# A change to a kernel

A Trainium2 kernel in raw Bass. Each change is traced through the code before it is run; then its result is given, and at the end why.

## The inputs

From the reference program:

~~~python
kernel_name = 'mk_adj_resnorm_d4_adj_r2_d38b7b'
~~~

The reference program's inputs, by name, type and shape:

~~~text
x: float32 [4096, 128]
adj: float32 [4096, 4096]
L0_gnn_W1: float32 [128, 128]
L0_gnn_b1: float32 [128]
L0_gnn_W2: float32 [128, 128]
L0_gnn_b2: float32 [128]
L1_gnn_Wq: float32 [128, 128]
L1_gnn_bq: float32 [128]
L1_gnn_Wk: float32 [128, 128]
L1_gnn_bk: float32 [128]
L1_gnn_Wv: float32 [128, 128]
L1_gnn_bv: float32 [128]
L1_gnn_Ws: float32 [128, 128]
L1_gnn_bs: float32 [128]
L1_gnn_Wb: float32 [384, 1]
L2_gnn_W: float32 [128, 128]
L2_gnn_b: float32 [128]
L3_gnn_d_list: float32 [3, 4096]
L3_gnn_weight: float32 [128, 128]
L3_gnn_filt: float32 [3, 4096]
L3_gnn_bias: float32 [128]
~~~

## The kernel

This version passes the check below. Parts that the changes do not touch are left out, as marked.

~~~python
from contextlib import ExitStack
import concourse.bass as bass
from concourse import mybir
from concourse.alu_op_type import AluOpType as ALU
ds = bass.ds
N, F, P = 4096, 128, 128
NB = N // P
CH = 512
BPC = CH // P
NCH = N // CH
TQ = 4
TC = NB // TQ
K_NEAR = 4
HEADS, C = 4, 32
JD = 3
LN_EPS = 1e-5
SPLIT = 64.0
MASKED = -1e30
# ... lines 19 to 28 stand in the diff
        self.eng, self.sem, self.base, self.turn, self.n = eng, sem, 0, None, 0
    def link(self, ins):
        self.n += 1
        ins.then_inc(self.sem, 1)
        self.eng.wait_ge(self.sem, self.value())
    def value(self):
        if self.turn is None:
            return self.base + self.n
        i, first, per_turn = self.turn
        return i * per_turn + (self.base + self.n - first * per_turn)
    def enter(self, i, first, per_turn):
        self.base, self.n, self.turn = self.base + self.n, 0, (i, first, per_turn)
# ... lines 41 to 44 left out
def graph_layers_kernel(nc, x, adj, W1, b1, W2, b2, Wq, bq, Wk, bk, Wv, bv, Ws, bs, Wb, Wh, bh,
# ... lines 46 to 48 left out
    X_AX = mybir.AxisListType.X
# ... lines 50 to 52 left out
    with ctx:
        def sb(name, shape, dt=f32):
            return ctx.enter_context(nc.sbuf_tensor(name, shape, dt))
        def sem(name):
            return ctx.enter_context(nc.semaphore(name))
        RES = TQ - 1
        xres = sb("xres", [P, NB * F])
# ... lines 60 to 62 left out
        adj_rows = sb("adj_rows", [P, N])
        maskb = sb("maskb", [P, 2, N], bf16)
        yT_sb = sb("yT_sb", [P, 2, CH])
        ident = sb("ident", [P, P])
# ... lines 67 to 69 left out
        wq4 = sb("wq4", [P, HEADS, 4, C])
        wk4 = sb("wk4", [P, HEADS, 4, C])
        bq4 = sb("bq4", [P, HEADS])
        bk4 = sb("bk4", [P, HEADS])
        bias_sb = sb("bias_sb", [P, 6, F])
        wb_sb = sb("wb_sb", [P, 3 * F])
# ... lines 76 to 105 left out
        gat = adj_rows[:, 0:2 * K_NEAR * F].rearrange("p (s n f) -> p s n f", s=2, n=K_NEAR)
        near_u = adj_rows[:, 2 * CH:4 * CH].rearrange("p (b f) -> p b f", f=F)
        e_tx = sb("e_tx", [P, 2 * CH])
        e_t, e_exp = e_tx[:, 0:CH], e_tx[:, CH:2 * CH]
        e_cq = sb("e_cq", [P, 2 * CH])
        e_c, e_q = e_cq[:, 0:CH], e_cq[:, CH:2 * CH]
# ... lines 112 to 114 left out
        oc = sb("oc", [P, 2, CH])
        xst = sb("xst", [P, 2, F])
        xTst = sb("xTst", [P, 2, P])
# ... lines 118 to 125 stand in the diff
        den4 = sb("den4", [P, HEADS])
        rden4 = sb("rden4", [P, HEADS])
        oTs = sb("oTs", [P, HEADS, P])
        cat = e_tx[:, 0:6 * F].rearrange("p (s n) -> p s n", s=2)
        cat_t = oc[:, 0, 0:3 * F]
        gate_z = sb("gate_z", [P, 1])
        gate_e = sb("gate_e", [P, 1])
        gate_b = sb("gate_b", [P, 1])
        att = sb("att", [P, F])
        xr_new = oc[:, 1, 0:F]
        o_sum = oc[:, 1, F:2 * F]
        st6 = sb("st6", [P, 6])
        mv = sb("mv", [P, 2])
        a_std = sb("a_std", [P, 1])
        a_rstd = sb("a_rstd", [P, 1])
        PS = ctx.enter_context(nc.psum_tensor("PS", [P, 8 * CH], f32))
        def bank(b):
            return PS[:, b * CH:(b + 1) * CH]
# ... lines 144 to 152 left out
        kst = R2[:, :].bitcast(f16).rearrange("p (h n) -> p h n", h=HEADS)
        key_rows = [tiles[:, 2, :], tiles[:, 3, :]]
        att_w = [tiles[:, h, :] for h in range(HEADS)]
        V = XA
        W_1, W_2, W_H, W_F, W_Q, W_K, W_V, W_S = (w_sb[:, i, :] for i in range(8))
        B_1, B_2, B_H, B_F, B_V, B_S = (bias_sb[:, i, :] for i in range(6))
# ... lines 159 to 164 left out
        def over_features(vec, n=BPC, f=F):
            return vec.unsqueeze(2).to_broadcast([P, n, f])
# ... lines 167 to 216 left out
        k_stacked = sem("k_stacked")
        mask_rows_in = sem("mask_rows_in")
        mask_ready = sem("mask_ready")
        xst_ready = sem("xst_ready")
        xT_turned = sem("xT_turned")
        xT_copied = sem("xT_copied")
        xr_ready = sem("xr_ready")
        xr_taken = sem("xr_taken")
        q_ready = sem("q_ready")
        q_halved = sem("q_halved")
        q_stacked = sem("q_stacked")
        s_ready = sem("s_ready")
        s_taken = sem("s_taken")
        max_ready = sem("max_ready")
        exp_done = sem("exp_done")
        pt_ready = sem("pt_ready")
        pt_by_act = sem("pt_by_act")
        pt_by_dve = sem("pt_by_dve")
        o_ready = sem("o_ready")
        o_copied = sem("o_copied")
        o_turned = sem("o_turned")
        gate_in = sem("gate_in")
        gate_exp = sem("gate_exp")
        avar_ready = sem("avar_ready")
        astd_ready = sem("astd_ready")
        att_done = sem("att_done")
        passed = sem("passed")
        act_link = sem("act_link")
# ... lines 245 to 264 left out
        def apart(eng):
            eng.sem_inc(passed, 1)
        block = ctx.enter_context(nc.Block())
        @block.sync
        def _(sp):
# ... lines 270 to 272 left out
            def load_rows(j, q):
                src = adj[ds(j * CH, CH), q * TC * P:(q + 1) * TC * P]
# ... lines 275 to 288 left out
            def load_tile(j, q):
                sp.dma_start(tiles16[:, q, :, :, :].rearrange("p a c n -> p (a c n)"),
                             adjT[ds((j * TQ + q) * P, P), :]).then_inc(tile_in[q], 16)
            def slot_free(k, j, q):
                if q < RES:
                    sp.wait_ge(tile_used[q], j + (loads_before(k, q) - (1 if is_kept(k, q) else 0)))
                else:
                    sp.wait_ge(y_ready, j + NCH * k)
# ... lines 297 to 302 left out
            sp.wait_ge(bank_turned, (NCH * TQ - 1) * TC)
            sp.wait_ge(rows_summed, NCH * TQ - 1)
            sp.wait_ge(adjT_out[0], 16)
            load_tile(0, 0)
            sp.wait_ge(bank_turned, NCH * TQ * TC)
            sp.wait_ge(rows_summed, NCH * TQ)
            sp.wait_ge(adjT_out[1], 16)
            load_tile(0, 1)
            for i in range(2):
                sp.wait_ge(adjT_out[i], 16 * NCH * TQ // 2)
                load_tile(0, 2 + i)
            load_rest(K_AGG1)
            for q in range(TQ):
                slot_free(K_AGG2, 0, q)
                if q >= 2:
                    sp.wait_ge(near_found, NB)
                load_tile(0, q)
            load_rest(K_AGG2)
            def load_mask_rows(b):
                sp.dma_start(adj_rows[:, :], adj[ds(b * P, P), :]).then_inc(mask_rows_in, 16)
            sp.wait_ge(att_done, 1)
            load_mask_rows(0)
            with sp.Fori(1, NB) as b:
                sp.wait_ge(mask_ready, b)
                apart(sp)
                load_mask_rows(b)
            def keep_tile(q):
                sp.dma_start(kept[q].rearrange("p a c n -> p (a c n)"), adjT[q * P:(q + 1) * P, :])\
# ... lines 331 to 337 stand in the diff
            for k in (K_HOP1, K_HOP2, K_FRM1, K_FRM2):
                slot_free(k, 0, RES)
                load_tile(0, RES)
                load_rest(k)
            for s in range(2):
                sp.wait_ge(out_stored[s], 16 * NCH // 2)
        @block.gpsimd
        def _(pool):
            pool.memset(ident[:, :], 0.0).then_inc(made, 1)
            pool.wait_ge(made, 1)
            pool.affine_select(out=ident[:, :], in_=ident[:, :], compare_op=ALU.not_equal, fill=1.0,
                               base=0, pattern=[[-1, P]], channel_multiplier=1).then_inc(made, 1)
            fills = [(eps_ln, LN_EPS), (zero1, 0.0), (neg_half, -0.5 * SPLIT ** 2), (ones3, 1.0)]
            fills += [(lo_q[C * r:C * (r + 1)], -1.0 if r >= 2 else 0.0) for r in range(4)]
            fills += [(lo_k[C * r:C * (r + 1)], -1.0 if r % 2 else 0.0) for r in range(4)]
# ... lines 353 to 356 left out
            def gather(b, s):
# ... lines 358 to 360 left out
                apart(pool)
# ... lines 362 to 371 left out
                    pool.wait_ge(u_ready, b - 1)
                    pool.wait_ge(rows_gathered[s], i * (16 * K_NEAR))
                    gather(b, s)
# ... lines 375 to 386 stand in the diff
            pe.wait_ge(fs_summed, 1)
            pe.transpose(PS[:, 0:NB], frm_t[:, 0, :], ident[0:NB, 0:NB]).then_inc(fs_turned, 1)
            pe.wait_ge(deg_ready, 1)
            def turn_tile(j, q, first):
                pe.wait_ge(rows_in[q % 2], j * 32 + 16 * (q // 2 + 1))
                for c in range(TC):
                    if not first:
                        pe.wait_ge(bank_split, j * (TQ * TC) + ((q - 1) * TC + c + 1))
                    for b in range(BPC):
                        src = tiles[:, q % 2, (b * TC + c) * P:(b * TC + c + 1) * P]
                        ins = pe.transpose(PS[:, c * CH + b * P:c * CH + (b + 1) * P], src, ident[:, :])
                    ins.then_inc(bank_turned, 1)
            def turn_chunk(j, first):
                for q in range(TQ):
                    turn_tile(j, q, first and q == 0)
# ... lines 402 to 405 left out
            def product(k):
                X = operand_of[k]
                first_c = NCH * k
                def quarter(j, s, q, head):
# ... lines 410 to 418 left out
                    for c in range(TC):
# ... lines 420 to 424 left out
                        ins = pe.matmul(bank(s), x_lo, t_hi, start=False,
                                        stop=(m == NB - 1 and k != K_AGG2), skip_group_check=True)
                    if q == RES:
                        if k != K_AGG2:
                            ins.then_inc(y_ready, 1)
# ... lines 430 to 480 left out
            def keys(b, first):
                z_hi, z_lo = (part[:, ds(b * P, P)] for part in zT)
                for g in range(NG):
                    if not first:
                        pe.wait_ge(keys_copied, b * NG + (g + 1 - NG))
                    for h in range(GRP // CH):
# ... lines 487 to 491 left out
                        ins = pe.matmul(PS[:, o:o + CH], ones3[:, :], sq3[:, o:o + CH], start=False,
                                        stop=True)
                    ins.then_inc(keys_ready, 1)
# ... lines 495 to 497 left out
            pe.wait_ge(keys_copied, NB * NG)
            product(K_AGG2)
            def kv_chunk(j, s, first):
                pe.wait_ge(kx_staged, j + 1)
                for b in range(BPC):
                    ins = pe.transpose(bank(4 + s)[:, b * P:(b + 1) * P], oc[:, s, b * P:(b + 1) * P],
                                       ident[:, :])
                ins.then_inc(kx_turned, 1)
# ... lines 506 to 508 left out
                for b in range(BPC):
                    ins = pe.matmul(bank(6 + s)[:, b * P:(b + 1) * P], yT_sb[:, s, b * P:(b + 1) * P],
                                    W_V, start=True, stop=True)
                ins.then_inc(v_ready, 1)
                for h in range(HEADS):
                    if not (first and s == 0):
                        pe.wait_ge(k_halved, j * HEADS + (h + 1 - HEADS))
                    pe.matmul(bank(h), wk4[:, h, :, :].rearrange("p r c -> p (r c)"), yT_sb[:, s, :],
                              start=True, stop=True).then_inc(k_ready, 1)
            pe.wait_ge(att_done, 1)
            kv_chunk(0, 0, True)
            kv_chunk(1, 1, True)
            with pe.Fori(1, NCH // 2) as i:
                kv_chunk(i * 2, 0, False)
# ... lines 523 to 615 stand in the diff
            with pe.Fori(1, NB // 2 - 1) as i:
                for s in range(2):
                    for h in range(HEADS):
                        phase(i * 2 + s, s, h, True, True, True)
# ... lines 620 to 626 stand in the diff
        @block.scalar
        def _(act):
            chain = Count(act, act_link)
            act.wait_ge(made, N_MADE)
            def store_tile(t, q):
                act.wait_ge(bank_split, t * TC + TC)
                act.dma_start(adjT[ds(t * P, P), :],
                              tiles16[:, 2 + q % 2, :, :, :].rearrange("p a c n -> p (a c n)"))\
                    .then_inc(adjT_out[q % 2], 16)
            def copy_tile(j, q, first, fresh):
                if not fresh:
                    act.wait_ge(adjT_out[q % 2], j * 32 + 16 * (q // 2))
                for c in range(TC):
                    act.wait_ge(bank_turned, j * (TQ * TC) + (q * TC + c + 1))
                    act.activation(tiles16[:, 2 + q % 2, 0, c, :], bank(c), ACT.Copy, scale=SPLIT)\
# ... lines 642 to 651 left out
            act.activation(deg[:, :], rowsum[:, :], ACT.Sqrt, bias=zero1[:, :]).then_inc(deg_root, 1)
            def product(k):
                first_c = NCH * k
                def chunk(j, s, n_ln, n_sw):
# ... lines 656 to 658 left out
                    if k == K_AGG1:
# ... lines 660 to 665 left out
                        act.sem_inc(zT_ready, 1)
# ... lines 667 to 670 left out
                    if k in (K_AGG2, K_HOP2, K_FRM2):
                        act.wait_ge(var_ready, j + (n_ln + 1))
                        act.activation(e_std[:, :], e_var[:, :], ACT.Sqrt, scale=1.0 / F,
                                       bias=eps_ln[:, :]).then_inc(std_ready, 1)
# ... lines 675 to 684 left out
            def keys(b, s, first):
                if not first:
                    act.wait_ge(near_found, b - 1)
                for g in range(NG):
                    act.wait_ge(keys_ready, b * NG + (g + 1))
                    act.activation(key_rows[s][:, g * GRP:(g + 1) * GRP], PS[:, g * GRP:(g + 1) * GRP],
                                   ACT.Copy).then_inc(keys_copied, 1)
# ... lines 692 to 699 left out
            act.activation(near_t[:, :], near_s[:, :], ACT.Sqrt, bias=zero1[:, :]).then_inc(s_near, 1)
# ... lines 701 to 704 left out
            act.activation(deg[:, :], rdeg2[:, :], ACT.Sqrt, bias=zero1[:, :]).then_inc(deg2_root, 1)
# ... lines 706 to 709 left out
            def kv_chunk(j, s, first):
                act.wait_ge(kx_turned, j + 1)
                if not first:
                    act.wait_ge(k_ready, j * HEADS - HEADS)
                act.activation(yT_sb[:, s, :], bank(4 + s), ACT.Copy).then_inc(kx_copied, 1)
                for h in range(HEADS):
                    r = h % 2
# ... lines 717 to 723 stand in the diff
                                   scale=SPLIT)\
                        .then_inc(k_halved, 1)
            khi = maskb[:, 0, 0:2 * CH].bitcast(f16).rearrange("p (r n) -> p r n", r=2)
            kv_chunk(0, 0, True)
            kv_chunk(1, 1, True)
# ... lines 729 to 744 stand in the diff
                    ins = act.activation(q_hi[:, hh, :], src, ACT.Identity, bias=bq4[:, h:h + 1],
                                   scale=SPLIT)
                ins.then_inc(q_halved, 1)
            def exponentials(v, s, h, i):
                if i == 0:
                    act.wait_ge(max_ready, v + 1)
                w = att_w[h][:, i * EXP:(i + 1) * EXP]
                act.activation(w, w, ACT.Exp, bias=nbias[:, h:h + 1], scale=ATT_SCALE / SPLIT ** 2,
# ... lines 753 to 762 stand in the diff
                act.activation(gate_e[:, :], gate_z[:, :], ACT.Exp, scale=-1.0, bias=zero1[:, :])\
                    .then_inc(gate_exp, 1)
            def root(b):
                act.wait_ge(avar_ready, b + 1)
                act.activation(a_std[:, :], mv[:, 1:2], ACT.Sqrt, bias=eps_ln[:, :]).then_inc(astd_ready, 1)
# ... lines 768 to 793 stand in the diff
                for h in range(HEADS):
                    phase(s, s, h, s > 0, True)
            with act.Fori(1, NB // 2 - 1) as i:
                for s in range(2):
                    for h in range(HEADS):
                        phase(i * 2 + s, s, h, True, True)
# ... lines 800 to 806 stand in the diff
                product(k)
        @block.vector
        def _(dve):
            chain = Count(dve, dve_link)
            link = chain.link
            dve.wait_ge(consts_in, N_CONSTS)
            dve.wait_ge(made, N_MADE)
            link(dve.tensor_tensor(frm_t[:, :, :], frm[:, 0, :, :], frm[:, 1, :, :], ALU.mult))
            link(dve.tensor_tensor(frm_t[:, :, :], frm_t[:, :, :], frm[:, 0, :, :], ALU.mult))
            link(dve.tensor_tensor(frm_t[:, 0, :], frm_t[:, 0, :], frm_t[:, 1, :], ALU.add))
            dve.tensor_tensor(frm_t[:, 0, :], frm_t[:, 0, :], frm_t[:, 2, :], ALU.add).then_inc(fs_summed, 1)
            for h in range(HEADS):
                for w4, w in ((wq4, W_Q), (wk4, W_K)):
                    link(dve.tensor_copy(w4[:, h, :, :], w[:, C * h:C * (h + 1)].unsqueeze(1)
# ... lines 821 to 824 left out
            dve.tensor_copy(fscale[:, :], PS[:, 0:NB]).then_inc(deg_ready, 1)
# ... lines 826 to 831 left out
            def sum_rows(j, q):
                dve.wait_ge(rows_in[q % 2], j * 32 + 16 * (q // 2 + 1))
                dve.tensor_reduce(rs_part[:, q, ds(j * BPC, BPC)],
                                  tiles[:, q % 2, :].rearrange("p (b m) -> p b m", b=BPC),
                                  X_AX, ALU.add).then_inc(rows_summed, 1)
# ... lines 837 to 845 left out
            def split(k, j, src):
                hi, lo = (part[:, ds(j * CH, CH)] for part in operand_of[k])
                link(dve.tensor_scalar(hi, src, SPLIT, None, ALU.mult))
                dve.scalar_tensor_tensor(lo, src, SPLIT, hi, ALU.mult, ALU.subtract).then_inc(x_ready[k], 1)
# ... lines 850 to 974 left out
            def search(b, s):
                dve.wait_ge(keys_copied, b * NG + NG)
# ... lines 977 to 991 left out
            dve.tensor_scalar(near_s[:, :], near_s[:, :], 0.0, 1e-10, ALU.max, ALU.add).then_inc(d_near, 1)
            dve.wait_ge(s_near, 2)
            link(dve.tensor_reduce(rdeg2[:, :], ns, X_AX, ALU.add))
            dve.tensor_tensor(rdeg2[:, :], rdeg2[:, :], rowsum[:, :], ALU.add).then_inc(deg2_ready, 1)
            link(dve.tensor_scalar(near_s[:, :], near_s[:, :], SPLIT ** 2, None, ALU.mult))
            dve.wait_ge(deg2_root, 1)
            link(dve.reciprocal(rdeg2[:, :], deg[:, :]))
            scale_x(K_AGG2, rdeg2)
            product(K_AGG2)
            khi = maskb[:, 0, 0:2 * CH].bitcast(f16).rearrange("p (r n) -> p r n", r=2)
            def stage_chunk(j, s):
                dve.tensor_copy(oc[:, s, :], xres[:, ds(j * CH, CH)]).then_inc(kx_staged, 1)
            def kv_chunk(j, s, nxt):
                if nxt:
# ... lines 1006 to 1008 left out
                dve.tensor_tensor(by_block(V[:, ds(j * CH, CH)]), by_block(bank(6 + s)), over_blocks(B_V),
                                  ALU.add).then_inc(v_taken, 1)
# ... lines 1011 to 1017 stand in the diff
                kv_chunk(i * 2, 0, True)
                kv_chunk(i * 2 + 1, 1, True)
# ... lines 1020 to 1039 stand in the diff
            def stack_queries(b, s, pr):
# ... lines 1041 to 1129 stand in the diff
            chain.leave(NB // 2 - 2)
# ... lines 1131 to 1139 stand in the diff
            for k in (K_HOP1, K_HOP2, K_FRM1, K_FRM2):
                product(k)
_INS = ['x', 'adj', 'L0_gnn_W1', 'L0_gnn_b1', 'L0_gnn_W2', 'L0_gnn_b2', 'L1_gnn_Wq', 'L1_gnn_bq',
# ... lines 1143 to 1163 left out
~~~

## The check

Each version is built for the chip and then run in the instruction-level simulator with its race detector on. The run must end, and the outputs must be finite and agree with the reference within bounds. A version can fail by a data race, a semaphore race, a deadlock, NaN or inf, wrong values, a read of memory that it has not written, or a refusal by the build. The simulator fills memory that was never written with NaN and refuses most reads of bytes that still belong to an earlier tile.

## Change 1, to the kernel above

~~~diff
--- before.py
+++ after.py
@@ -19,10 +19,13 @@
 ATT_SCALE = 1.0 / float(C) ** 0.5
 GRP = 1024
 NG = N // GRP
-EXP = 2048
+EXP = 1024
 STEPS = NB // 4
-ACT_STEPS = [0, 1, 3, 4, 6, 7]
-DVE_STEPS = [t for t in range(STEPS) if t not in ACT_STEPS]
+DVE_STEPS = [1, 4, 6]
+ACT_STEPS = [t for t in range(STEPS) if t not in DVE_STEPS]
+S_RING = 2
+T_RING = 4
+LAG = 3
 K_AGG1, K_AGG2, K_HOP1, K_HOP2, K_FRM1, K_FRM2 = range(6)
 class Count:
     def __init__(self, eng, sem):
@@ -118,8 +121,8 @@
         q_full = sb("q_full", [P, 2, P])
         q_hi = sb("q_hi", [P, 2, P], f16)
         qst = sb("qst", [P, 2, HEADS, P], f16)
-        pts = e_cq[:, :].rearrange("p (s n) -> p s n", s=2)
-        mx_part = sb("mx_part", [P, NG])
+        pts = [e_c, e_q, yT_sb[:, 0, :], yT_sb[:, 1, :]]
+        mx_part = sb("mx_part", [P, STEPS])
         mx4 = sb("mx4", [P, 2, HEADS])
         nbias = sb("nbias", [P, HEADS])
         den = sb("den", [P, 2, HEADS, N // EXP])
@@ -331,7 +334,7 @@
                     .then_inc(kept_in[q], 16)
             sp.wait_ge(mask_ready, NB)
             keep_tile(0)
-            sp.wait_ge(s_ready, NB * HEADS * NG)
+            sp.wait_ge(s_ready, NB * HEADS * STEPS)
             keep_tile(1)
             keep_tile(2)
             sp.wait_ge(pt_ready, NB * HEADS * STEPS)
@@ -375,12 +378,21 @@
             pool.wait_ge(k_stacked, NCH * HEADS)
             def stage_x(b, s):
                 pool.tensor_copy(xst[:, s, :], xres[:, ds(b * F, F)]).then_inc(xst_ready, 1)
-            stage_x(0, 0)
-            stage_x(1, 1)
+            def mask(b, s):
+                pool.wait_ge(mask_rows_in, b * 16 + 16)
+                apart(pool)
+                pool.tensor_scalar(maskb[:, s, :], adj_rows[:, :], 0.0, MASKED, ALU.is_equal, ALU.mult)\
+                    .then_inc(mask_ready, 1)
+            for s in range(2):
+                stage_x(s, s)
+            mask(1, 1)
             with pool.Fori(1, NB // 2) as i:
                 for s in range(2):
-                    pool.wait_ge(xT_turned, i * 2 + (s - 1))
-                    stage_x(i * 2 + s, s)
+                    b = i * 2 + s
+                    pool.wait_ge(xT_turned, b - 1)
+                    stage_x(b, s)
+                    pool.wait_ge(s_taken, (b - 1) * (HEADS * STEPS))
+                    mask(b, s)
         @block.tensor
         def _(pe):
             pe.wait_ge(made, N_MADE)
@@ -523,93 +535,94 @@
                 kv_chunk(i * 2 + 1, 1, False)
             pe.wait_ge(k_stacked, NCH * HEADS)
             pe.wait_ge(v_taken, NCH)
-            OUT = 6 * CH
-            MISC = 7 * CH
-            def turn_x(b, s, prev):
+            def turn_x(b, s, m):
                 pe.wait_ge(xst_ready, b + 1)
-                if prev:
-                    pe.wait_ge(gate_in, b - 2)
-                pe.transpose(PS[:, MISC:MISC + P], xst[:, s, :], ident[:, :]).then_inc(xT_turned, 1)
-            def queries(b, s, pr):
+                pe.transpose(bank(m)[:, 0:P], xst[:, s, :], ident[:, :]).then_inc(xT_turned, 1)
+            def queries(b, s, pr, m):
                 if pr == 0:
                     pe.wait_ge(xT_copied, b + 1)
-                    pe.matmul(PS[:, MISC:MISC + F], xTst[:, s, :], W_S, start=True,
+                    pe.matmul(bank(m)[:, 0:F], xTst[:, s, :], W_S, start=True,
                               stop=True).then_inc(xr_ready, 1)
                 else:
                     pe.wait_ge(xr_taken, b + 1)
+                    pe.wait_ge(q_halved, b * 2 + 1)
                 for hh in range(2):
-                    o = MISC + P + hh * P
-                    ins = pe.matmul(PS[:, o:o + P], wq4[:, 2 * pr + hh, :, :].rearrange("p r c -> p (r c)"),
+                    o = P + hh * P
+                    ins = pe.matmul(bank(m)[:, o:o + P],
+                                    wq4[:, 2 * pr + hh, :, :].rearrange("p r c -> p (r c)"),
                                     xTst[:, s, :], start=True, stop=True)
                 ins.then_inc(q_ready, 1)
-            def scores(v, qb, s, h, i, first):
-                if i == 0 and h % 2 == 0:
+            def scores(v, qb, s, h, t, first):
+                if t == 0 and h % 2 == 0:
                     pe.wait_ge(q_stacked, qb * 2 + (h // 2 + 1))
-                if not (first and i < 2):
-                    pe.wait_ge(s_taken, v * NG + (i - 1))
-                for n in range(GRP // CH):
-                    o = i * GRP + n * CH
-                    p_o = (i % 2) * GRP + n * CH
-                    ins = pe.matmul(PS[:, p_o:p_o + CH], qst[:, s, h, :], kst[:, h, o:o + CH],
-                                    start=True, stop=True)
-                ins.then_inc(s_ready, 1)
+                if not (first and t < S_RING):
+                    pe.wait_ge(s_taken, v * STEPS + (t - S_RING + 1))
+                pe.matmul(bank(t % S_RING), qst[:, s, h, :], kst[:, h, t * CH:(t + 1) * CH],
+                          start=True, stop=True).then_inc(s_ready, 1)
             def turn_weights(v, h, t):
-                if t % (STEPS * EXP // N) == 0:
-                    pe.wait_ge(exp_done, v * (N // EXP) + (t * 4 * P // EXP + 1))
+                if t % (EXP // CH) == 0:
+                    pe.wait_ge(exp_done, v * (N // EXP) + (t // (EXP // CH) + 1))
                 for r in range(4):
                     col = (4 * t + r) * P
-                    o = (4 + t % 2) * CH + r * P
-                    ins = pe.transpose(PS[:, o:o + P], att_w[h][:, col:col + P], ident[:, :])
+                    ins = pe.transpose(bank(S_RING + t % T_RING)[:, r * P:(r + 1) * P],
+                                       att_w[h][:, col:col + P], ident[:, :])
                 ins.then_inc(pt_ready, 1)
-            def weigh_values(b, v, h, t, prev):
+            def weigh_values(b, s, v, h, t, prev, prevprev):
                 if t in ACT_STEPS:
                     pe.wait_ge(pt_by_act, v * len(ACT_STEPS) + (ACT_STEPS.index(t) + 1))
                 else:
                     pe.wait_ge(pt_by_dve, v * len(DVE_STEPS) + (DVE_STEPS.index(t) + 1))
                 if t == 0 and h == 0 and prev:
-                    pe.wait_ge(o_copied, b)
+                    if prevprev:
+                        pe.wait_ge(gate_in, b - 1)
+                    else:
+                        pe.wait_ge(q_halved, 4)
                 for r in range(4):
                     m = 4 * t + r
-                    ins = pe.matmul(PS[C * r:C * (r + 1), OUT + h * P:OUT + (h + 1) * P],
+                    ins = pe.matmul(bank(6 + s)[C * r:C * (r + 1), h * P:(h + 1) * P],
                                     V[:, m * F + C * h:m * F + C * (h + 1)],
-                                    pts[:, t % 2, r * P:(r + 1) * P], start=(t == 0),
+                                    pts[t % T_RING][:, r * P:(r + 1) * P], start=(t == 0),
                                     stop=(t == STEPS - 1), skip_group_check=True,
                                     tile_position=(0, C * r))
                 if t == STEPS - 1 and h == HEADS - 1:
                     ins.then_inc(o_ready, 1)
-            def turn_out(b, s, asked):
+            def turn_out(b, m, asked):
                 pe.wait_ge(o_copied, b + 1)
                 if asked:
                     pe.wait_ge(q_halved, b * 2 + 6)
                 for h in range(HEADS):
-                    ins = pe.transpose(PS[:, MISC + h * P:MISC + (h + 1) * P], oTs[:, h, :], ident[:, :])
+                    ins = pe.transpose(bank(m)[:, h * P:(h + 1) * P], oTs[:, h, :], ident[:, :])
                 ins.then_inc(o_turned, 1)
             def phase(b, s, h, prev, prevprev, nxt):
                 v = b * HEADS + h
                 for t in range(STEPS):
+                    if t >= LAG:
+                        weigh_values(b, s, v, h, t - LAG, prev, prevprev)
+                    elif h > 0:
+                        weigh_values(b, s, v - 1, h - 1, STEPS + t - LAG, prev, prevprev)
+                    elif prev:
+                        weigh_values(b - 1, 1 - s, v - 1, HEADS - 1, STEPS + t - LAG, True, True)
                     turn_weights(v, h, t)
-                    if t > 0:
-                        weigh_values(b, v, h, t - 1, prev)
-                    if t % 2 == 0 and (h < 2 or nxt):
+                    if h < 2 or nxt:
                         scores(v + 2, b if h < 2 else b + 1, s if h < 2 else 1 - s, (h + 2) % HEADS,
-                               t // 2, False)
-                    if h == 0 and nxt:
-                        if t == 0:
-                            turn_x(b + 1, 1 - s, prevprev)
-                        if t == 4:
-                            queries(b + 1, 1 - s, 0)
-                    if h == 1:
-                        if t == 0 and nxt:
-                            queries(b + 1, 1 - s, 1)
-                        if t == 5 and prev:
-                            turn_out(b - 1, 1 - s, nxt)
-                weigh_values(b, v, h, STEPS - 1, prev)
-            turn_x(0, 0, False)
-            queries(0, 0, 0)
-            queries(0, 0, 1)
+                               t, False)
+                    if nxt and h == 0 and t == 5:
+                        if prev:
+                            pe.wait_ge(o_copied, b)
+                        else:
+                            pe.wait_ge(xr_taken, 1)
+                            pe.wait_ge(q_halved, 2)
+                        turn_x(b + 1, 1 - s, 7 - s)
+                    if nxt and h == 1 and t % 4 == 0:
+                        queries(b + 1, 1 - s, t // 4, 7 - s)
+                    if prev and h == 2 and t == 0:
+                        turn_out(b - 1, 7 - s, nxt)
+            turn_x(0, 0, 7)
+            queries(0, 0, 0, 7)
+            queries(0, 0, 1, 7)
             for v in range(2):
-                for i in range(NG):
-                    scores(v, 0, 0, v, i, v == 0)
+                for t in range(STEPS):
+                    scores(v, 0, 0, v, t, v == 0)
             for s in range(2):
                 for h in range(HEADS):
                     phase(s, s, h, s > 0, False, True)
@@ -620,7 +633,9 @@
             for s in range(2):
                 for h in range(HEADS):
                     phase(NB - 2 + s, s, h, True, True, s == 0)
-            turn_out(NB - 1, 1, False)
+            for t in range(STEPS - LAG, STEPS):
+                weigh_values(NB - 1, 1, NB * HEADS - 1, HEADS - 1, t, True, True)
+            turn_out(NB - 1, 7, False)
             pe.wait_ge(att_done, NB + 1)
             for k in (K_HOP1, K_HOP2, K_FRM1, K_FRM2):
                 product(k)
@@ -717,7 +732,7 @@
                     act.wait_ge(k_ready, j * HEADS + (h + 1))
                     if not (first and s == 0 and h < 2):
                         act.wait_ge(k_stacked, j * HEADS + (h - 1))
-                    act.activation(pts[:, r, :], bank(h), ACT.Identity, bias=bk4[:, h:h + 1],
+                    act.activation(pts[r], bank(h), ACT.Identity, bias=bk4[:, h:h + 1],
                                    scale=SPLIT)\
                         .then_inc(act_link, 1)
                     act.activation(khi[:, r, :], bank(h), ACT.Identity, bias=bk4[:, h:h + 1],
@@ -729,16 +744,16 @@
             with act.Fori(1, NCH // 2) as i:
                 kv_chunk(i * 2, 0, False)
                 kv_chunk(i * 2 + 1, 1, False)
-            def copy_xT(b, s):
+            def copy_xT(b, s, m):
                 act.wait_ge(xT_turned, b + 1)
-                act.activation(xTst[:, s, :], PS[:, 7 * CH:7 * CH + P], ACT.Copy).then_inc(xT_copied, 1)
-            def halve_queries(b, s, pr, first):
+                act.activation(xTst[:, s, :], bank(m)[:, 0:P], ACT.Copy).then_inc(xT_copied, 1)
+            def halve_queries(b, s, pr, m, first):
                 act.wait_ge(q_ready, b * 2 + (pr + 1))
                 if not (first and pr == 0):
                     act.wait_ge(q_stacked, b * 2 + pr)
                 for hh in range(2):
                     h = 2 * pr + hh
-                    src = PS[:, 7 * CH + P + hh * P:7 * CH + P + (hh + 1) * P]
+                    src = bank(m)[:, P + hh * P:P + (hh + 1) * P]
                     act.activation(q_full[:, hh, :], src, ACT.Identity, bias=bq4[:, h:h + 1],
                                    scale=SPLIT)\
                         .then_inc(act_link, 1)
@@ -753,10 +768,10 @@
                                accum_out=den[:, s, h, i:i + 1]).then_inc(exp_done, 1)
             def copy_turned(v, t):
                 act.wait_ge(pt_ready, v * STEPS + (t + 1))
-                act.activation(pts[:, t % 2, :], bank(4 + t % 2), ACT.Copy).then_inc(pt_by_act, 1)
-            def copy_out(b, s):
+                act.activation(pts[t % T_RING], bank(S_RING + t % T_RING), ACT.Copy).then_inc(pt_by_act, 1)
+            def copy_out(b, m):
                 act.wait_ge(o_ready, b + 1)
-                act.activation(oTs[:, :, :].rearrange("p r n -> p (r n)"), bank(6), ACT.Copy)\
+                act.activation(oTs[:, :, :].rearrange("p r n -> p (r n)"), bank(m), ACT.Copy)\
                     .then_inc(o_copied, 1)
             def gate(b):
                 act.wait_ge(gate_in, b + 1)
@@ -768,26 +783,23 @@
             def phase(b, s, h, prev, nxt):
                 v = b * HEADS + h
                 for t in range(STEPS):
+                    if prev and h == 0 and t == LAG:
+                        copy_out(b - 1, 7 - s)
                     if t in ACT_STEPS:
                         copy_turned(v, t)
-                    if h == 0:
-                        if t == 0 and prev:
-                            copy_out(b - 1, 1 - s)
-                        if t == 1 and nxt:
-                            copy_xT(b + 1, 1 - s)
-                        if t == 6 and nxt:
-                            halve_queries(b + 1, 1 - s, 0, False)
-                    if h == 1 and t == 1 and nxt:
-                        halve_queries(b + 1, 1 - s, 1, False)
-                    if h == 2 and t == 4 and prev:
+                    if nxt and h == 0 and t == 6:
+                        copy_xT(b + 1, 1 - s, 7 - s)
+                    if nxt and h == 1 and t % 4 == 2:
+                        halve_queries(b + 1, 1 - s, t // 4, 7 - s, False)
+                    if prev and h == 3 and t == 0:
                         gate(b - 1)
-                    if h == 3 and t == 4 and prev:
+                    if prev and h == 3 and t == 6:
                         root(b - 1)
-                    if t in (1, 4) and (h < HEADS - 1 or nxt):
-                        exponentials(v + 1, s if h < HEADS - 1 else 1 - s, (h + 1) % HEADS, t // 4)
-            copy_xT(0, 0)
-            halve_queries(0, 0, 0, True)
-            halve_queries(0, 0, 1, True)
+                    if t % 2 == 1 and (h < HEADS - 1 or nxt):
+                        exponentials(v + 1, s if h < HEADS - 1 else 1 - s, (h + 1) % HEADS, t // 2)
+            copy_xT(0, 0, 7)
+            halve_queries(0, 0, 0, 7, True)
+            halve_queries(0, 0, 1, 7, True)
             for i in range(N // EXP):
                 exponentials(0, 0, 0, i)
             for s in range(2):
@@ -800,7 +812,7 @@
             for s in range(2):
                 for h in range(HEADS):
                     phase(NB - 2 + s, s, h, True, s == 0)
-            copy_out(NB - 1, 1)
+            copy_out(NB - 1, 7)
             gate(NB - 1)
             root(NB - 1)
             for k in (K_HOP1, K_HOP2, K_FRM1, K_FRM2):
@@ -1011,7 +1023,7 @@
                 for h in range(HEADS):
                     dve.wait_ge(k_halved, j * HEADS + (h + 1))
                     dve.scalar_tensor_tensor(kst[:, h, ds(j * CH, CH)], khi[:, h % 2, :], lo_k[:, :],
-                                             pts[:, h % 2, :], ALU.mult, ALU.add).then_inc(k_stacked, 1)
+                                             pts[h % 2], ALU.mult, ALU.add).then_inc(k_stacked, 1)
             stage_chunk(0, 0)
             stage_chunk(1, 1)
             with dve.Fori(0, NCH // 2 - 1) as i:
@@ -1020,20 +1032,15 @@
             kv_chunk(NCH - 2, 0, False)
             kv_chunk(NCH - 1, 1, False)
             dve.wait_ge(k_stacked, NCH * HEADS)
-            def mask(b, s):
-                dve.wait_ge(mask_rows_in, b * 16 + 16)
-                dve.tensor_scalar(maskb[:, s, :], adj_rows[:, :], 0.0, MASKED, ALU.is_equal, ALU.mult)\
-                    .then_inc(mask_ready, 1)
-            def take_scores(v, s, h, i):
-                dve.wait_ge(s_ready, v * NG + (i + 1))
+            def take_scores(v, s, h, t):
+                dve.wait_ge(s_ready, v * STEPS + (t + 1))
                 apart(dve)
-                o = (i % 2) * GRP
                 dve.tensor_tensor_reduce(
-                    out=att_w[h][:, i * GRP:(i + 1) * GRP], in0=PS[:, o:o + GRP],
-                    in1=maskb[:, s, i * GRP:(i + 1) * GRP], scale=1.0, scalar=-3.0e38, op0=ALU.add,
-                    op1=ALU.max, accum_out=mx_part[:, i:i + 1]).then_inc(s_taken, 1)
-                if i == NG - 1:
-                    dve.wait_ge(s_taken, v * NG + (i + 1))
+                    out=att_w[h][:, t * CH:(t + 1) * CH], in0=bank(t % S_RING),
+                    in1=maskb[:, s, t * CH:(t + 1) * CH], scale=1.0, scalar=-3.0e38, op0=ALU.add,
+                    op1=ALU.max, accum_out=mx_part[:, t:t + 1]).then_inc(s_taken, 1)
+                if t == STEPS - 1:
+                    dve.wait_ge(s_taken, v * STEPS + (t + 1))
                     link(dve.tensor_reduce(mx4[:, s, h:h + 1], mx_part[:, :], X_AX, ALU.max))
                     dve.tensor_scalar(nbias[:, h:h + 1], mx4[:, s, h:h + 1], -ATT_SCALE / SPLIT ** 2, None,
                                       ALU.mult).then_inc(max_ready, 1)
@@ -1041,89 +1048,108 @@
                 dve.wait_ge(q_halved, b * 2 + (pr + 1))
                 dve.scalar_tensor_tensor(qst[:, s, 2 * pr:2 * pr + 2, :], q_hi[:, :, :], lo_q[:, :],
                                          q_full[:, :, :], ALU.mult, ALU.add).then_inc(q_stacked, 1)
-            def take_xr(b, s):
+            def take_xr(b, m):
                 dve.wait_ge(xr_ready, b + 1)
-                dve.tensor_tensor(xr_new[:, :], PS[:, 7 * CH:7 * CH + F], B_S, ALU.add)\
-                    .then_inc(xr_taken, 1)
+                dve.tensor_tensor(xr_new[:, :], bank(m)[:, 0:F], B_S, ALU.add).then_inc(xr_taken, 1)
             def keep_xr(b, s):
                 dve.wait_ge(xr_taken, b + 1)
                 link(dve.tensor_copy(cat[:, s, F:2 * F], xr_new[:, :]))
             def copy_turned(v, t):
                 dve.wait_ge(pt_ready, v * STEPS + (t + 1))
-                dve.tensor_copy(pts[:, t % 2, :], bank(4 + t % 2)).then_inc(pt_by_dve, 1)
-            def normalise(b, s):
-                dve.wait_ge(o_turned, b + 1)
-                link(dve.tensor_reduce(den4[:, :], den[:, s, :, :], X_AX, ALU.add))
-                link(dve.reciprocal(rden4[:, :], den4[:, :]))
-                link(dve.scalar_tensor_tensor(rden4[:, :], mx4[:, s, :], MASKED / 10, rden4[:, :],
-                                              ALU.is_gt, ALU.mult))
-                link(dve.tensor_reduce(o_sum[:, :].rearrange("p (h c) -> p h c", h=HEADS),
-                                       bank(7).rearrange("p (h r c) -> p h c r", h=HEADS, r=4),
-                                       X_AX, ALU.add))
-                link(dve.tensor_tensor(cat[:, s, 0:F].rearrange("p (c h) -> p h c", h=HEADS),
-                                       o_sum[:, :].rearrange("p (h c) -> p h c", h=HEADS),
-                                       over_features(rden4[:, :], HEADS, C), ALU.mult))
-                link(dve.tensor_tensor(cat[:, s, 2 * F:3 * F], cat[:, s, 0:F], cat[:, s, F:2 * F],
-                                       ALU.subtract))
-                link(dve.tensor_tensor_reduce(out=cat_t[:, :], in0=cat[:, s, :], in1=wb_sb[:, :], scale=1.0,
-                                              scalar=0.0, op0=ALU.mult, op1=ALU.add,
-                                              accum_out=gate_z[:, :]))
-                dve.sem_inc(gate_in, 1)
-            def blend(b, s):
-                dve.wait_ge(gate_exp, b + 1)
-                link(dve.tensor_scalar(gate_b[:, :], gate_e[:, :], 1.0, None, ALU.add))
-                link(dve.reciprocal(gate_b[:, :], gate_b[:, :]))
-                link(dve.tensor_scalar(gate_b[:, :], gate_b[:, :], -1.0, None, ALU.mult))
-                link(dve.scalar_tensor_tensor(att[:, :], cat[:, s, 2 * F:3 * F], gate_b[:, :],
-                                              cat[:, s, 0:F], ALU.mult, ALU.add))
-                link(dve.tensor_tensor(att[:, :], att[:, :], xres[:, ds(b * F, F)], ALU.add))
-                link(dve.bn_stats(st6[:, :], att[:, :]))
-                apart(dve)
-                link(dve.bn_aggr(mv[:, :], st6[:, :]))
-                dve.sem_inc(avar_ready, 1)
-            def finish(b, s):
-                dve.wait_ge(astd_ready, b + 1)
-                link(dve.reciprocal(a_rstd[:, :], a_std[:, :]))
-                dve.tensor_scalar(xres[:, ds(b * F, F)], att[:, :], mv[:, 0:1], a_rstd[:, :], ALU.subtract,
-                                  ALU.mult).then_inc(att_done, 1)
+                dve.tensor_copy(pts[t % T_RING], bank(S_RING + t % T_RING)).then_inc(pt_by_dve, 1)
+            def weigh_heads(b, s, part):
+                if part == 0:
+                    dve.wait_ge(exp_done, b * (HEADS * N // EXP) + (HEADS * N // EXP))
+                    link(dve.tensor_reduce(den4[:, :], den[:, s, :, :], X_AX, ALU.add))
+                elif part == 1:
+                    link(dve.reciprocal(rden4[:, :], den4[:, :]))
+                else:
+                    link(dve.scalar_tensor_tensor(rden4[:, :], mx4[:, s, :], MASKED / 10, rden4[:, :],
+                                                  ALU.is_gt, ALU.mult))
+            def normalise(b, s, m, part):
+                if part == 0:
+                    dve.wait_ge(o_turned, b + 1)
+                    link(dve.tensor_reduce(o_sum[:, :].rearrange("p (h c) -> p h c", h=HEADS),
+                                           bank(m).rearrange("p (h r c) -> p h c r", h=HEADS, r=4),
+                                           X_AX, ALU.add))
+                elif part == 1:
+                    link(dve.tensor_tensor(cat[:, s, 0:F].rearrange("p (c h) -> p h c", h=HEADS),
+                                           o_sum[:, :].rearrange("p (h c) -> p h c", h=HEADS),
+                                           over_features(rden4[:, :], HEADS, C), ALU.mult))
+                elif part == 2:
+                    link(dve.tensor_tensor(cat[:, s, 2 * F:3 * F], cat[:, s, 0:F], cat[:, s, F:2 * F],
+                                           ALU.subtract))
+                else:
+                    link(dve.tensor_tensor_reduce(out=cat_t[:, :], in0=cat[:, s, :], in1=wb_sb[:, :],
+                                                  scale=1.0, scalar=0.0, op0=ALU.mult, op1=ALU.add,
+                                                  accum_out=gate_z[:, :]))
+                    dve.sem_inc(gate_in, 1)
+            def blend(b, s, part):
+                if part == 0:
+                    dve.wait_ge(gate_exp, b + 1)
+                    link(dve.tensor_scalar(gate_b[:, :], gate_e[:, :], -1.0, -1.0, ALU.mult, ALU.add))
+                elif part == 1:
+                    link(dve.reciprocal(gate_b[:, :], gate_b[:, :]))
+                elif part == 2:
+                    link(dve.scalar_tensor_tensor(att[:, :], cat[:, s, 2 * F:3 * F], gate_b[:, :],
+                                                  cat[:, s, 0:F], ALU.mult, ALU.add))
+                elif part == 3:
+                    link(dve.tensor_tensor(att[:, :], att[:, :], xres[:, ds(b * F, F)], ALU.add))
+                elif part == 4:
+                    link(dve.bn_stats(st6[:, :], att[:, :]))
+                else:
+                    apart(dve)
+                    link(dve.bn_aggr(mv[:, :], st6[:, :]))
+                    dve.sem_inc(avar_ready, 1)
+            def finish(b, part):
+                if part == 0:
+                    dve.wait_ge(astd_ready, b + 1)
+                    link(dve.reciprocal(a_rstd[:, :], a_std[:, :]))
+                else:
+                    dve.tensor_scalar(xres[:, ds(b * F, F)], att[:, :], mv[:, 0:1], a_rstd[:, :],
+                                      ALU.subtract, ALU.mult).then_inc(att_done, 1)
             def phase(b, s, h, prev, nxt):
                 v = b * HEADS + h
                 for t in range(STEPS):
-                    if t % 2 == 0 and (h < 2 or nxt):
+                    if t in DVE_STEPS:
+                        copy_turned(v, t)
+                    if h < 2 or nxt:
                         if h == 2 and t == 0:
                             dve.wait_ge(mask_ready, b + 2)
-                        take_scores(v + 2, s if h < 2 else 1 - s, (h + 2) % HEADS, t // 2)
-                    if t in DVE_STEPS:
-                        copy_turned(v, t)
-                    if h == 1 and t == 3 and nxt:
-                        stack_queries(b + 1, 1 - s, 1)
-                if h == 0 and nxt:
-                    stack_queries(b + 1, 1 - s, 0)
-                    take_xr(b + 1, 1 - s)
-                    mask(b + 1, 1 - s)
-                if h == 1:
-                    if prev:
-                        normalise(b - 1, 1 - s)
-                    if nxt:
+                        take_scores(v + 2, s if h < 2 else 1 - s, (h + 2) % HEADS, t)
+                    if h == 0 and prev and t < 3:
+                        weigh_heads(b - 1, 1 - s, t)
+                    if h == 1 and nxt:
+                        if t == 1:
+                            take_xr(b + 1, 7 - s)
+                        if t in (4, 7):
+                            stack_queries(b + 1, 1 - s, t // 5)
+                    if h == 2 and prev and 2 <= t < 6:
+                        normalise(b - 1, 1 - s, 7 - s, t - 2)
+                    if h == 3 and prev:
+                        if 1 <= t < 7:
+                            blend(b - 1, 1 - s, t - 1)
+                    if h == 3 and nxt and t == 6:
                         keep_xr(b + 1, 1 - s)
-                if h == 2 and prev:
-                    blend(b - 1, 1 - s)
-                if h == 3 and prev:
-                    finish(b - 1, 1 - s)
-            mask(0, 0)
+                    if h == 3 and prev and t == 7:
+                        finish(b - 1, 0)
+                        finish(b - 1, 1)
+            dve.wait_ge(mask_rows_in, 16)
+            dve.tensor_scalar(maskb[:, 0, :], adj_rows[:, :], 0.0, MASKED, ALU.is_equal, ALU.mult)\
+                .then_inc(mask_ready, 1)
             stack_queries(0, 0, 0)
-            take_xr(0, 0)
+            take_xr(0, 7)
             stack_queries(0, 0, 1)
             keep_xr(0, 0)
             dve.wait_ge(mask_ready, 1)
             for v in range(2):
-                for i in range(NG):
-                    take_scores(v, 0, v, i)
+                for t in range(STEPS):
+                    take_scores(v, 0, v, t)
             for s in range(2):
                 for h in range(HEADS):
                     phase(s, s, h, s > 0, True)
             with dve.Fori(1, NB // 2 - 1) as i:
-                chain.enter(i, 1, 2 * (4 + 7 + 7 + 1 + 1))
+                chain.enter(i, 1, 2 * (4 + 3 + 4 + 6 + 1 + 1))
                 for s in range(2):
                     for h in range(HEADS):
                         phase(i * 2 + s, s, h, True, True)
@@ -1131,9 +1157,14 @@
             for s in range(2):
                 for h in range(HEADS):
                     phase(NB - 2 + s, s, h, True, s == 0)
-            normalise(NB - 1, 1)
-            blend(NB - 1, 1)
-            finish(NB - 1, 1)
+            for part in range(3):
+                weigh_heads(NB - 1, 1, part)
+            for part in range(4):
+                normalise(NB - 1, 1, 7, part)
+            for part in range(6):
+                blend(NB - 1, 1, part)
+            for part in range(2):
+                finish(NB - 1, part)
             dve.wait_ge(att_done, NB + 1)
             for j in range(NCH):
                 split(K_HOP1, j, xres[:, j * CH:(j + 1) * CH])
~~~

### Trace

1. Hunks in order.
- Constants: EXP 2048→1024, DVE_STEPS [1,4,6], ACT_STEPS [0,2,3,5,7], S_RING 2, T_RING 4, LAG 3.
- Buffers: `pts` becomes e_c, e_q and the two halves of yT_sb. `mx_part` goes 4→8 columns and `den` 2→4 per head.
- SP: `s_ready` target becomes NB*HEADS*STEPS.
- Pool: takes over `mask` for b≥1 (adj_rows, maskb, mask_ready, s_taken).
- PE: scores in banks 0-1, turned weights in banks 2-5, outputs in bank 6+s. The x/query work and turned output of the other slot go in bank 7-s. Values lag by 3.
- ACT: same banks, new positions, four exp pieces per head.
- DVE: `kst` reads pts[h % 2], the mask leaves, and normalise, blend and finish are cut into parts; link count 2*19.

2. Space and operands. `mx_part` grows by 16 bytes per partition and `den` by 2*4*2*4 = 64, so space does not decide. Pool's `tensor_scalar` uses SBUF on both sides, so the no-PSUM rule holds. New PSUM reads are by ACT and DVE, with one PSUM input each.

3. Masks. DVE writes mask 0 after mask_rows_in 16, giving mask_ready 1. SP then loads rows 1 (count 32), and Pool `mask(1, 1)` gives 2. For b=2 Pool waits `s_taken` ≥ (2-1)*32 = 32, all takes of batch 0, and overwrites slot 0. For b=31 it waits 960, batches 0..29. DVE needs mask b+1 at h=2, t=0 of phase b, by `wait_ge(mask_ready, b + 2)`. Mask b+1 waits for the takes of batch b-1, all made by phase b-1, h=1, so no cycle. Two engines raise mask_ready, but Pool's first increment follows DVE's through SP's load. maskb slot 0 held `khi`, and Pool's first write there is far behind k_stacked.

4. Score ring. `scores` t waits s_taken ≥ v*8+t-1, covering take t-2 of the same bank. For v=1, t=0 it waits 7, so take 6 of v=0 (bank 0) is done. Initial v=0, t<2 need nothing: k_stacked covers banks 0 and 1. The totals are 32*4*8 = 1024, matching SP's wait. att_w[(h+2)%4] was last turned at v-2, before these scores in PE order.

5. Weight ring. At t, PE issues weigh(t-3), turn(t), scores. Is bank 2+t%4 free? Its last content, t-4, was copied before weigh(t-4) could pass `pt_by_act` or `pt_by_dve`. Is pts[t%4] free? The copy waits pt_ready for t, later in PE order than weigh(t-4), and the Trainium skill's TensorE page says matmuls complete in program order. Crossing a head, t=0,1,2 weigh 5,6,7 of v-1; 8 is a multiple of 4, so slots agree. Counts use `v * len(ACT_STEPS)` = 5v and 3v. yT_sb is first overwritten at t=2, after all K work is stacked.

6. Exponentials. At odd t, i = 0..3; each head raises exp_done by 4. PE asks v*4 + t//2 + 1 at even t. ACT's i=0 for v+1 asks max_ready v+2, produced in phase v-1. Weigh_heads for b-1 waits 16b, which is exactly the heads through 4b-1. Its `den` slot is next written at h=3, behind max_ready from later DVE work.

7. Banks 6 and 7, middle phase b, bank m=7-s. Weigh 5..7 of batch b-1 end at h=0, t=2; ACT `copy_out` at t=3; PE waits o_copied b at t=5 and turns x of b+1 there. ACT copies xT at t=6. PE queries part 0 at h=1, t=0, after xT_copied. Part 1 at t=4 waits xr_taken and q_halved b'*2+1. `turn_out` at h=2, t=0 waits q_halved 2b+4, both halves of b+1. Normalise reads at h=2, t=2. Batch b+1 accumulates in m next phase at t=3, behind `gate_in` ≥ b. Phase 0 uses bank 7 for x of batch 1 after xr_taken 1 and q_halved 2. Batch 1's accumulation waits q_halved 4. Batch 2 in bank 6 waits gate_in 1. All have a closing line.

8. Is the accumulation broken by another start in the same bank? Head h starts only after step 7 of head h-1, and turn_x and queries go in the other of banks 6 and 7. The has_written rule is kept.

9. `take_xr` now waits only xr_ready, which fires before the two query matmuls of part 0 finish in the same bank. Can the DVE read meet those PE writes? At h=1, t=1 DVE first does `copy_turned(v, 1)`, needing pt_ready from turn(1), and take_scores t=1. PE issues both after `queries(..., 0, ...)` at t=0. In-order completion closes it. At the start, stack_queries(0,0,0) comes first and waits q_halved 1.

10. Same place, ACT: `halve_queries` part 0 at t=2 reads columns 128..383 of bank m while DVE may read columns 0..127. ACT waits pt_ready t=2 and q_ready; neither depends on xr_taken. The old code had stack_queries before take_xr, ordering the two. The new code leaves two reads of one bank × quadrant unordered, and the Trainium skill's PSUM page counts reads against reads as collisions. No bytes are written by either, so values and byte-level ordering are unharmed. Whether the simulator's bank check counts two readers is not printed, so this stays a residual risk.

11. DVE links per batch: take 4, weigh 3, normalise 4, blend 6, finish 1, keep 1 = 19, matching `2 * (4 + 3 + 4 + 6 + 1 + 1)`. Blend: gate_b = -e-1, then its reciprocal, equals the old negated reciprocal.

12. Are the parts in a safe order? keep_xr at h=3, t=6 overwrites the cat middle of batch b-1, last read by normalise parts 2 and 3 at h=2, t=4,5. xr_new lives from h=1, t=1 until then; o_sum and cat_t are other columns of oc. mx4 of slot 1-s is read at h=0, t=2 and rewritten from h=2. rden4 survives to h=2, t=3.

13. Cycles. PE h=1, t=4 needs DVE t=1 and ACT t=2. ACT t=6 needs q_stacked from DVE t=4 (`t // 5` = 0), and DVE t=7 needs ACT t=6. At h=3, ACT t=6 root needs blend part 5 at DVE t=6, whose turn and scores PE can issue without ACT t=6. DVE t=7 needs the root. Gate at h=3, t=0 needs DVE h=2, t=5. Each points backwards, so no cycle.

14. Tail. Three weigh steps for v=127 raise o_ready to 32; ACT copies bank 7, PE turns it there, and DVE finishes batch 31, so att_done reaches 33 = NB+1. The kept tile targets are in left-out lines; their waits still cover the last masks and scores.

15. Forecast: the riskiest new access is the early `take_xr` read. Against PE it is closed by pt_ready and s_ready at t=1; against ACT's read it is open only as a reader-reader bank meeting. No certain failure is found, so a pass is expected, with a bank conflict as the alternative.

Verdict before the run: it passes the check (chance of passing: 77 in 100).

### Result

The version failed with a data race.

~~~text
PsumBankConflict: PSUM bank conflict (core 0): Activation READ(PS) and the earlier DVE READ(PS) both use PSUM bank 7, partitions 0-31, and nothing orders them: the earlier instruction is DVE instruction #915 and engine Activation is only synchronized with DVE instructions through #909.
Prior Instruction I-9500 : DVE TensorTensor wait:S[xr_ready]>=2 out=[dt.float32@oc_set+512:[[1024, 128], [1, 128]]] in=[dt.float32@PS_set+3584:[[4096, 128], [1, 128]], dt.float32@bias_sb_set+640:[[768, 128], [1, 128]]] op=AluOpType.add  update:S[xr_taken]++1
Current Instruction I-7441 : ACT Activation wait:S[q_stacked]>=2 out=[dt.float32@q_full_set:[[256, 128], [1, 128]]] in=[dt.float32@PS_set+3712:[[4096, 128], [1, 128]], dt.float32@bq4_set:[[4, 128], [1, 1]], 64, 0] func=ActivationFunctionType.Identity  update:S[act_link]++1
~~~

## Trying a fix

Step 10 found it. DVE #915 is `take_xr` for batch 1 (`xr_ready` 2, offset 3584); the Activation is `halve_queries` part 0 (offset 3712, `q_stacked` 2), synchronized only through #909. It must wait for `xr_taken`; the prologue's part 0 must not, since its `take_xr` comes later.

~~~diff
--- before.py
+++ after.py
@@ -752,4 +752,5 @@
                 if not (first and pr == 0):
                     act.wait_ge(q_stacked, b * 2 + pr)
+                    act.wait_ge(xr_taken, b + 1)
                 for hh in range(2):
                     h = 2 * pr + hh
~~~

The wait puts each later part 0 read behind `take_xr`; the prologue is already ordered by `q_halved`. For a deadlock, `take_xr` at h=1, t=1 would have to need ACT's later halving, but it needs only the part 0 matmuls and work of steps 0 and 1. No count or space changes. The remaining risk is a fault that the first stop hid, in the loop, the Pool masks or the left-out tail. Chance of passing: 84 in 100.

The patched version passed the check.

The run confirms that ordering the two bank 7 reads clears the conflict and that no hidden fault stops the check; the patched version was not run on a chip. The patch cures the fault. It gives up the overlap of these reads and fixes their order, DVE first. The part 1 wait adds nothing, since PE's part 1 already waits for `xr_taken`. "It must wait for `xr_taken`" is too strong: `stack_queries` before `take_xr` would order them too.

## Why change 1 failed

The rule comes from the Trainium skill's PSUM page: ScalarE and VectorE may not touch one bank × quadrant at once, reads included.

Before the change, `stack_queries(b + 1, 1 - s, 0)` stood in front of `take_xr`, and its `q_halved` wait put the ACT reads first.

A chip would be harmed if the reads overlap: the page measured error 1004 and mostly wrong data for this pairing.

The trace in hindsight. Step 10 found the exact pair and also what had protected it, then dismissed it: "No bytes are written by either, so values and byte-level ordering are unharmed." That is false. The PSUM page, which the step cites, says that colliding readers mostly get wrong data, two reads at disjoint columns included. The step left open whether the simulator counts two readers, although the page names ScalarE reads against VectorE reads among the pairings that raise the collision error.

Step 7's "All have a closing line" holds for the handovers that it lists, which are between PE and each reader; it never paired the two readers. Step 15 then ranked the open pair below a pass.

Step 9 holds for the failing version and the patched version: `copy_turned(v, 1)` in the loop, and `stack_queries(0, 0, 0)` at the start, put PE's part 0 writes before the DVE read.

To carry over. When a change reorders two PSUM readers on ACT and DVE, look for a semaphore path between every pair of their accesses to one bank × quadrant, reads against reads and disjoint columns included. A pair left without one is a fault, not a residual risk.
